# A change to a kernel

A Trainium2 kernel in raw Bass. Each change is traced through the code before it is run; then its result is given, and at the end why.

## The inputs

The reference program's inputs, by name, type and shape:

~~~text
L0_attn_x: float32 [2, 1024, 128]
L0_attn_qkv_w: float32 [384, 128]
L0_attn_qkv_b: float32 [384]
L0_attn_out_w: float32 [128, 128]
L0_attn_out_b: float32 [128]
L0_ffn_ln1_weight: float32 [128]
L0_ffn_ln1_bias: float32 [128]
L0_ffn_ln2_weight: float32 [128]
L0_ffn_ln2_bias: float32 [128]
L0_ffn_qkv_weight: float32 [256, 128]
L0_ffn_proj_weight: float32 [128, 128]
L0_ffn_router_weight: float32 [128, 8]
L0_ffn_moe_w1: float32 [8, 128, 512]
L0_ffn_moe_w2: float32 [8, 512, 128]
~~~

## The kernel

This version passes the check below. Parts that the changes do not touch are left out, as marked.

~~~python
from contextlib import ExitStack
import concourse.bass as bass
from concourse import mybir
F32 = mybir.dt.float32
BF16 = mybir.dt.bfloat16
U32 = mybir.dt.uint32
ALU = mybir.AluOpType
ACT = mybir.ActivationFunctionType
AX = mybir.AxisListType
P = 128
S = 2
N = 1024
D = 128
H = 16
DH = D // H
NB = N // P
NT = S * NB
HALF = N // 2
QUARTER = N // 4
RING = 3
TURN_COLS = 32
GROUP = 4
KEPT = 2 * GROUP
SCALE = float(DH) ** -0.5
PARTS = 3
PRODUCTS = PARTS * PARTS * DH
ROW_ALIBI = PRODUCTS
ROW_MAX = ROW_ALIBI + 3 * NB
K_MAX = ROW_MAX
K_EXP = ROW_MAX + PARTS
SLOTS = 4
SAVED = (48, 16, 16, 48)
FIRST = 4
PIECE_BANK = (6, 0, 1, 5, 1, 2, 7, 0)
V_BANK = (2, 7, 6, 0)
TURN_BANK = (4, 5, 3, 4)
W_BANK, LATE_BANK = 3, 1
TC = 4
CHUNKS = NT // TC
LAST = CHUNKS - 1
PER_S = CHUNKS // S
UNITS_C = H // 2
UNITS = CHUNKS * UNITS_C
PAIRS_C = UNITS_C // 2
PAIRS = CHUNKS * PAIRS_C
HALVES = 2 * UNITS
HALVES_C = 2 * UNITS_C
EXPERTS = 8
TOP = 2
CAP = 640
CT = CAP // P
F = 512
FT = F // P
KV = 8
QKV = 256
EPS = 1e-5
LAST_BANKS = (6, 7, 2, 3, 4)
XW = D + 2
TO = D
WEIGHT = D + 1
SMALL_DMAS = 9
WEIGHT_DMAS = 4
FILLS = EXPERTS + TOP * NT // 8
SCATTERS = 4
# ... lines 65 to 67 left out
STAGES = SCATTER3 + 1
ENTRIES = {PROJECT: 1, T1: 1, QKV_MM: 2, ATT_T: 1, PROJECT2: 1, T2: 1, LOGITS: 1, RANK: 1}
AT = (
# ... lines 71 to 77 left out
TAIL = ([(stage, LAST - 1) for stage in range(T2, ROUTE_B + 1)]
# ... lines 79 to 82 left out
def hooks(half):
    for c in range(LAST):
        for stage in range(STAGES):
            if AT[c // PER_S].get(stage, HALVES) == half - HALVES_C * (c + 1):
                yield stage, c
def ring_places():
# ... lines 89 to 98 left out
    for stage, c in TAIL:
        if stage in ENTRIES:
            late[stage, c] = n
            n += ENTRIES[stage]
    return exps, late
EXP_PLACE, LATE_PLACE = ring_places()
def head_of(m, e):
    u = m % UNITS_C
    return 4 * (u // 2) + 2 * e + u % 2
def loads_by(m):
    return sum(5 + 5 * (k == 0) + (k % UNITS_C < SLOTS) for k in range(m % SLOTS, m + 1, SLOTS))
def body(nc, t):
    with ExitStack() as ctx:
        def sb(name, shape, dt=F32):
            return ctx.enter_context(nc.sbuf_tensor(name, shape, dt))
        def sem(name):
            return ctx.enter_context(nc.semaphore(name))
        ps = ctx.enter_context(nc.psum_tensor("ps", [P, 8, 512], F32))
# ... lines 117 to 121 left out
        before, ones = sb("before", [P, P], BF16), sb("ones", [P, P], BF16)
# ... lines 123 to 129 left out
        bias_qk, bias_q_scaled = sb("bias_qk", [P, 2]), sb("bias_q_scaled", [P, 1])
        parts = sb("parts", [P, 4, PARTS, 512], BF16)
        v_all = sb("v_all", [P, S * H, NB, DH])
        q_stacks = sb("q_stacks", [K_EXP, SLOTS, N], BF16)
# ... lines 134 to 142 left out
        qkv = sb("qkv", [P, NT, QKV])
        x_t = qkv[:, 0:8, :].rearrange("p a n -> p (a n)")
        proj = qkv[:, 8:12, :].rearrange("p (b a) n -> p b (a n)", b=2)
        rest = qkv[:, 12:16, :].rearrange("p (b a) n -> p b (a n)", b=2)
        got = qkv
        heads = sb("heads", [P, 2, 2, 2, QUARTER])
        proj_rest = heads[:].rearrange("p b q k n -> p (b q) (k n)")
        turned = sb("turned", [P, 2, TC * P])
        moved = sb("moved", [P, 2, TC * P])
# ... lines 152 to 187 left out
        w_turned, w_kept = sem("w_turned"), sem("w_kept")
        x_turned, x_kept = sem("x_turned"), [sem(f"x_kept{g}") for g in range(NT // 4)]
        ld_columns, bq_ready, b_added = sem("ld_columns"), sem("bq_ready"), sem("b_added")
        qk_ready, qf_ready, q1_ready, r1_ready, q2_ready, q3_ready = (
            sem("qk_ready"), sem("qf_ready"), sem("q1_ready"), sem("r1_ready"), sem("q2_ready"), sem("q3_ready"))
        rest_left, rest_middle, rest_low = sem("rest_left"), sem("rest_middle"), sem("rest_low")
        rest_saved, first_loaded = sem("rest_saved"), sem("first_loaded")
        parts_saved = [sem(f"parts_saved{b}") for b in range(4)]
        v_ready, v_kept, v_zeros, v_ones = sem("v_ready"), sem("v_kept"), sem("v_zeros"), sem("v_ones")
        loaded = [sem(f"loaded{k}") for k in range(SLOTS)]
# ... lines 198 to 200 left out
        mx_full, mx_used = sem("mx_full"), sem("mx_used")
# ... lines 202 to 224 left out
        h_full, h_kept = sem("h_full"), sem("h_kept")
        y_full, y_kept = sem("y_full"), sem("y_kept")
        tile_full, tile_kept = sem("tile_full"), sem("tile_kept")
        y_sent = [sem(f"y_sent{u}") for u in range(2)]
        fetched = [sem(f"fetched{g}") for g in range(CHUNKS)]
        normed, written = sem("normed"), sem("written")
        q_dram, k_dram, out_dram, max_dram = t["q_dram"], t["k_dram"], t["out_dram"], t["max_dram"]
        xd, yt = t["xd"], t["yt"]
        E_ = EXPERTS
        block = ctx.enter_context(nc.Block())
        def tiles(c):
            return range(TC * c, TC * (c + 1))
        def chunk(c):
            return slice(TC * c, TC * (c + 1))
        def max_pair(k):
            first_bank = RING + 2 * (k % 2)
            return ps[:, first_bank:first_bank + 2, :]
        ps_o = ps[:, 7, 0:QUARTER]
        def turn_of(m):
            return m // SLOTS + 1
        def piece(y):
            s, k = y // 4, y % 4
            return s, (0, 1, 1, 0)[k], (0, 0, 1, 1)[k]
        def first_copies(y, e):
            c, half = piece(y)[1:]
            rows = slice(DH * head_of(0, e), DH * head_of(0, e) + DH)
            for i in range(PARTS):
                to = slice(PARTS * DH * i, PARTS * DH * (i + 1))
                if c == 0:
                    yield (q_stacks[to, 0, HALF * e:HALF * (e + 1)],
                           parts[rows, y, i, :].unsqueeze(1).broadcast_to([DH, PARTS, HALF]))
                else:
                    yield k_stacks[to, 0, e, HALF * half:HALF * (half + 1)], parts[rows, y, :, :]
        def each_expert(eng, body):
            body(0, 0)
            with eng.Fori(0, (E_ - 4) // 2) as turn:
                for u in (1, 2):
                    body(turn * 2 + u, u % 2)
            for e in range(E_ - 3, E_):
                body(e, e % 2)
        def has(e, ahead):
            return not isinstance(e, int) or e + ahead < E_
        @block.sync
        def _(sp):
            for g in range(NT // 4):
                s, blk = 4 * g // NB, 4 * g % NB
                sp.dma_start(x_tok[:, 4 * g:4 * g + 4, :], t["x"][s, blk * P:(blk + 4) * P, :].rearrange(
# ... lines 272 to 277 left out
            sp.dma_start(bias_all[:].rearrange("p h c d -> p (h c d)"),
                         t["qkv_b"].partition_broadcast(P)).then_inc(ld_bias, 16)
            def save(y):
                s, c, half = piece(y)
                cols = slice(half * 512, (half + 1) * 512)
                if c == 0:
                    for b, ready in enumerate((q1_ready, q2_ready, q3_ready)):
                        sp.wait_ge(ready, y + 1)
                        sp.dma_start(q_dram[s, :, b, :, cols], parts[:, y % 4, b, :]).then_inc(parts_saved[y % 4], 16)
                else:
                    sp.wait_ge(q3_ready, y + 1)
                    sp.dma_start(k_dram[s, :, :, :, cols].rearrange("h d p n -> (h d) p n"),
                                 parts[:, y % 4, :, :]).then_inc(parts_saved[y % 4], 16)
            def first_stack(y):
                sp.wait_ge(q3_ready, y + 1)
                for out, src in first_copies(y, 0):
                    sp.dma_start(out, src).then_inc(loaded[0], 16)
            def load_tables(m):
                slot, half, h = m % SLOTS, (m // UNITS_C) % 2, head_of(m, 0)
                sp.dma_start(k_stacks[ROW_ALIBI:ROW_MAX, slot, :, :],
                             t["c_alibi_k"][h:h + 3:2].rearrange("e r n -> r e n")).then_inc(loaded[slot], 16)
                if m % UNITS_C < SLOTS:
                    sp.dma_start(q_stacks[ROW_ALIBI:ROW_MAX, slot, :].rearrange("r (e n) -> r e n", e=2),
                                 t["c_alibi_q"][:, HALF * half:HALF * (half + 1)].unsqueeze(1).broadcast_to(
                                     [ROW_MAX - ROW_ALIBI, 2, HALF])).then_inc(loaded[slot], 16)
            def load_parts(m):
                slot, s, half = m % SLOTS, m // (2 * UNITS_C), (m // UNITS_C) % 2
                for e in range(2):
                    h = head_of(m, e)
                    sp.dma_start(q_stacks[0:PRODUCTS, slot, HALF * e:HALF * (e + 1)],
                                 q_dram[s, h, :, :, HALF * half:HALF * (half + 1)].rearrange(
                                     "p d n -> (p d) n").unsqueeze(1).broadcast_to([PARTS * DH, PARTS, HALF])
                                 ).then_inc(loaded[slot], 16)
                    sp.dma_start(k_stacks[0:PRODUCTS, slot, e, :],
                                 k_dram[s, h].rearrange("d p n -> (d p) n").unsqueeze(0).broadcast_to(
                                     [PARTS, PARTS * DH, N])).then_inc(loaded[slot], 16)
            def load_max(m):
                b = m % 2
                sp.wait_ge(max_swapped, m + 1)
                sp.dma_start(max_dram[b], max_turned[:, b, :]).then_inc(max_saved[b], 16)
                sp.wait_ge(max_saved[b], 16 * (m // 2) + 16)
                sp.dma_start(q_stacks[ROW_MAX:K_EXP, m % SLOTS, :].rearrange("a (i b r) -> a i b r", i=NB, b=4),
                             max_dram[b].rearrange("(b a i) r -> a i b r", b=4, a=4)[0:PARTS]
                             ).then_inc(max_loaded[m % SLOTS], 16)
            def send_out(p):
                sp.wait_ge(o_kept, p + 1)
                sp.dma_start(out_dram[p].rearrange("r a n -> a r n"), out_t[:, p % 2, :]).then_inc(out_sent[p % 2], 16)
            def load_heads(c, first, last):
                for p in range(max(PAIRS_C * c + last - 2, 0), PAIRS_C * c + last):
                    sp.wait_ge(out_sent[p % 2], 16 * (p // 2 + 1))
                rows = slice(P // PAIRS_C * first, P // PAIRS_C * last)
                sp.dma_start(heads[rows, c % 2].rearrange("p q k n -> p (q k n)"),
                             out_dram[PAIRS_C * c + first:PAIRS_C * c + last].rearrange(
                                 "p r (e a) n -> (p r e) (a n)", e=2)).then_inc(heads_loaded, 16)
            for m in range(3):
                load_tables(m)
            for y in range(3):
                first_stack(y)
                save(y)
            for b in range(3):
                sp.wait_ge(parts_saved[b], SAVED[b])
            load_parts(1)
            save(3)
            load_parts(2)
            load_max(0)
            for m in range(UNITS):
                if m % UNITS_C == 1 and m > UNITS_C:
                    load_heads(m // UNITS_C - 1, 0, PAIRS_C)
                if m + 3 < UNITS:
                    if m > 0:
                        sp.wait_ge(ring_full, EXP_PLACE[m - 1, NB - 1, 1] + 1)
                    if m + 3 == UNITS_C:
                        sp.wait_ge(parts_saved[3], SAVED[3])
                    if m + 3 == PER_S * UNITS_C:
                        sp.wait_ge(rest_saved, sum(SAVED))
                    load_tables(m + 3)
                    load_parts(m + 3)
                if m + 1 < UNITS:
                    load_max(m + 1)
                if m % 2 == 0 and m >= 2:
                    send_out(m // 2 - 1)
            load_heads(LAST, 0, PAIRS_C - 1)
            send_out(PAIRS - 1)
            load_heads(LAST, PAIRS_C - 1, PAIRS_C)
            def load_w(e, u):
                one = bass.ds(e, 1)
                sp.dma_start(w1[u][:], t["w1"][one].rearrange("o h f -> (o h) f")).then_inc(w_loaded[u], 16)
                sp.dma_start(w2[u][:], t["w2"][one].rearrange("o (a p) h -> p (o a) h", p=P)).then_inc(w_loaded[u], 16)
            def load_x(e, u):
                sp.dma_start(x_in[u], xd.rearrange("(e a p) w -> e p a w", a=CT, p=P)[bass.ds(e, 1)]
                             .rearrange("o p a w -> (o p) a w")).then_inc(x_loaded[u], 16)
            sp.wait_ge(scattered, 16 * TOP * NT)
            load_x(0, 0)
            load_x(1, 1)
            def body(e, u):
                if has(e, 2):
                    sp.wait_ge(e_kept, e + 1)
                    load_x(e + 2, u)
                    sp.wait_ge(y_full, e + 1)
                    load_w(e + 2, u)
# ... lines 378 to 390 left out
        def _(pool):
            pool.dma_start(distance[:], t["c_distance"]).then_inc(ld_const, 16)
            pool.dma_start(slope_eye[:, 0:4, :], t["c_slope_eye"][0:4].rearrange("h p n -> p h n")).then_inc(ld_const, 16)
            pool.dma_start(k_stacks[ROW_MAX:K_EXP, :, :, :].rearrange("r k e n -> r (k e) n"),
                           t["c_minus"].unsqueeze(1).broadcast_to([PARTS, 2 * SLOTS, N])).then_inc(ld_const, 16)
            pool.dma_start(wo_nat[:], t["out_w"]).then_inc(late_w, 16)
            pool.dma_start(wq_nat[:], t["qkv_w2"].rearrange("(a p) d -> p a d", p=P)).then_inc(late_w, 16)
            pool.dma_start(wp_nat[:], t["proj_w"]).then_inc(late_w, 16)
            pool.memset(v_unit[:], 0.0).then_inc(v_zeros, 1)
            pool.memset(max_parts[:], 0.0).then_inc(v_zeros, 1)
            pool.memset(no_bits[:], 0.0).then_inc(v_zeros, 1)
            pool.wait_ge(v_zeros, 3)
            for k in range(SLOTS):
                r = k % 2
                pool.memset(v_unit[:, k, :, :, 16 + DH * r:16 + DH * (r + 1)], 1.0).then_inc(v_ones, 1)
            pool.wait_ge(v_ones, SLOTS)
            pool.wait_ge(late_w, 48)
            pool.tensor_copy(wo_order[:].rearrange("p (g r e) -> p g r e", g=PAIRS_C, e=2),
                             wo_nat[:].rearrange("p (g e r) -> p g r e", g=PAIRS_C, e=2)).then_inc(wo_ordered, 1)
            for y in range(3):
                pool.wait_ge(q3_ready, y + 1)
                for out, src in first_copies(y, 1):
                    pool.dma_start(out, src).then_inc(first_loaded, 16)
            def split_rest(y):
                s, c, half = piece(y)
                k, b = y - FIRST, y % 4
                cols = slice(half * 512, (half + 1) * 512)
                pool.wait_ge(q1_ready, y + 1)
                if k == 0:
                    pool.wait_ge(q3_ready, FIRST)
                pool.tensor_tensor(rest[:, y % 2, :], proj_rest[:, k, :], parts[:, b, 0, :],
                                   ALU.subtract).then_inc(rest_left, 1)
                pool.wait_ge(rest_left, k + 1)
                pool.tensor_copy(parts[:, b, 1, :], rest[:, y % 2, :]).then_inc(rest_middle, 1)
                pool.wait_ge(rest_middle, k + 1)
                pool.tensor_tensor(parts[:, b, 2, :], rest[:, y % 2, :], parts[:, b, 1, :],
                                   ALU.subtract).then_inc(rest_low, 1)
                pool.wait_ge(rest_low, k + 1)
                if c == 0:
                    for i in range(PARTS):
                        pool.dma_start(q_dram[s, :, i, :, cols], parts[:, b, i, :]).then_inc(rest_saved, 16)
                else:
                    pool.dma_start(k_dram[s, :, :, :, cols].rearrange("h d p n -> (h d) p n"),
                                   parts[:, b, :, :]).then_inc(rest_saved, 16)
            def copy_v(m):
                slot, r, first = m % SLOTS, m % 2, m // (2 * UNITS_C) * H + head_of(m, 0)
                pool.tensor_copy(v_unit[:, slot, :, :, DH * r:DH * (r + 1)],
                                 v_all[:, first:first + 3:2, :, :].rearrange("p e j d -> p j e d")).then_inc(v_copied, 1)
            def split_max(m):
                b = m % 2
                src, rst, out = row_max[:, b, :], max_rest[:, b, :], max_parts[:, b, :]
                pool.wait_ge(mx_used, NB * m + NB)
                if m >= 2:
                    pool.wait_ge(max_swapped, m - 1)
                pool.tensor_tensor(out[:, 0:NB], src, no_bits[:], ALU.add).then_inc(split, 1)
                pool.wait_ge(split, 3 * m + 1)
                pool.tensor_tensor(rst, src, out[:, 0:NB], ALU.subtract).then_inc(split, 1)
                pool.wait_ge(split, 3 * m + 2)
                pool.tensor_tensor(out[:, NB:2 * NB], rst, no_bits[:], ALU.add).then_inc(split, 1)
                pool.wait_ge(split, 3 * m + 3)
                pool.tensor_tensor(out[:, 2 * NB:3 * NB], rst, out[:, NB:2 * NB], ALU.subtract).then_inc(max_split, 1)
            def fetch(m):
                if m < 2:
                    split_rest(6 + m)
                if m == 2:
                    pool.dma_start(out_b[:], t["out_b"].partition_broadcast(P)).then_inc(late_row, 16)
                if m == 4:
                    pool.wait_ge(late_row, 16)
                    pool.wait_ge(x_turned, NT // 4)
                    pool.tensor_tensor(x_tok[:], x_tok[:], out_b[:].unsqueeze(1).broadcast_to([P, NT, D]),
                                       ALU.add).then_inc(b_added, 1)
                if m == 0:
                    pool.memset(ones[:], 1.0)
                    pool.memset(minus_half[:], -0.5).then_inc(half_set, 1)
                    pool.memset(zeros[:], 0.0).then_inc(late_set, 1)
                    pool.memset(blank[:], 0.0).then_inc(late_set, 1)
                    pool.wait_ge(late_set, 2)
                    pool.memset(blank[:, :, TO:TO + 1], float(TOP * NT * P)).then_inc(late_set, 1)
                    with nc.allow_non_contiguous_dma(reason="one value per partition"):
                        for i, n in enumerate(("ln1_w", "ln1_b", "ln2_w", "ln2_b")):
                            pool.dma_start(ln[:, i:i + 1], t[n].rearrange("(d o) -> d o", o=1)).then_inc(small_loaded, 16)
                if m == 1:
                    pool.dma_start(router[:], t["router"]).then_inc(small_loaded, 16)
                    pool.dma_start(before[:], t["c_before"]).then_inc(small_loaded, 16)
                    pool.dma_start(expert_rank[:], t["c_experts"][0].partition_broadcast(P)).then_inc(small_loaded, 16)
                    pool.dma_start(expert_base[:], t["c_experts"][1].partition_broadcast(P)).then_inc(small_loaded, 16)
                    pool.dma_start(to_row[:], t["c_to_row"]).then_inc(small_loaded, 16)
                if m in (2, 3):
                    u = m - 2
                    pool.dma_start(w1[u][:], t["w1"][u]).then_inc(expert_w_loaded, 16)
                    pool.dma_start(w2[u][:], t["w2"][u].rearrange("(a p) h -> p a h", p=P)).then_inc(expert_w_loaded, 16)
                if m == 4:
                    pool.wait_ge(late_set, 3)
                if 4 <= m < 4 + EXPERTS:
                    e = m - 4
                    pool.dma_start(xd[e * CAP:(e + 1) * CAP, :].rearrange("(p a) w -> p (a w)", p=P),
                                   blank[:].rearrange("p a w -> p (a w)")).then_inc(filled, 16)
                i, rows = m - 4 - EXPERTS, 8 * P
                if 0 <= i < TOP * NT * P // rows:
                    pool.dma_start(yt[i * rows:(i + 1) * rows, :].rearrange("(p a) d -> p (a d)", p=P),
                                   zeros[:]).then_inc(filled, 16)
                if m == UNITS_C:
                    pool.wait_ge(small_loaded, 16 * SMALL_DMAS)
                    for k in range(TOP):
                        pool.tensor_copy(row_of[k][:, :, TO], to_row[:, k, :]).then_inc(rows_ready, 1)
            def inverse_root(i, src, c):
                pool.wait_ge(var_ready[src], c + 1)
                if c == 0:
                    pool.wait_ge(half_set, 1)
                pool.tensor_scalar(var_eps[i][:, chunk(c)], mv[src][:, chunk(c), 1], EPS, None,
                                   ALU.add).then_inc(var_raised[i], 1)
                pool.wait_ge(var_raised[i], c + 1)
                pool.tensor_tensor(rstd[i][:, chunk(c)], var_eps[i][:, chunk(c)], minus_half[:],
                                   ALU.pow).then_inc(rstd_ready[i], 1)
            def root_of_normed(c):
                mine = (slice(None), chunk(c))
                for k in range(2):
                    pool.wait_ge(rstd_ready[0] if k == 0 else unit_var, c + 1)
                    pool.tensor_tensor(normed_var[mine], mv[0][:, chunk(c), 1] if k == 0 else normed_var[mine],
                                       rstd[0][mine], ALU.mult).then_inc(unit_var if k == 0 else normed_var_ready, 1)
                pool.wait_ge(normed_var_ready, c + 1)
                pool.tensor_scalar(var_eps[1][mine], normed_var[mine], EPS, None, ALU.add).then_inc(var_raised[1], 1)
                pool.wait_ge(var_raised[1], c + 1)
                pool.tensor_tensor(rstd[1][mine], var_eps[1][mine], minus_half[:], ALU.pow).then_inc(rstd_ready[1], 1)
# ... lines 515 to 549 left out
                    pool.wait_ge(x2_ready, c + 1)
                    pool.tensor_copy(row_of[1][:, chunk(c), 0:D], row_of[0][:, chunk(c), 0:D]).then_inc(rows_ready, 1)
                    pool.wait_ge(hid2_ready, c + 1)
                    pool.tensor_tensor(x_tok[:, chunk(c), :].rearrange("p a d -> p (a d)"),
                                       x_tok[:, chunk(c), :].rearrange("p a d -> p (a d)"),
                                       hid[:, b].rearrange("p a d -> p (a d)"), ALU.add).then_inc(base_ready, 1)
                if SCATTER0 <= stage <= SCATTER3:
                    if stage == SCATTER0:
                        if c == 0:
                            pool.wait_ge(filled, 16 * FILLS)
                        pool.wait_ge(rows_ready, TOP + c + 1)
                        pool.wait_ge(slots_ready, c + 1)
                    first = (stage - SCATTER0) * TOP * TC // SCATTERS
                    for i in range(first, first + TOP * TC // SCATTERS):
                        k, j = i // TC, i % TC
                        pool.indirect_dma_start(
                            out=xd, out_offset=bass.IndirectOffsetOnAxis(ap=slot_u[c][:, k, j:j + 1], axis=0),
                            in_=row_of[k][:, TC * c + j, :], in_offset=None, bounds_check=E_ * CAP - 1,
                            oob_is_err=False).then_inc(scattered, 16)
            pool.wait_ge(v_kept, 2)
            copy_v(0)
            copy_v(1)
            copy_v(2)
            split_rest(4)
            pool.dma_start(slope_eye[:, 4:H, :], t["c_slope_eye"][4:H].rearrange("h p n -> p h n")).then_inc(ld_slopes, 16)
            split_max(0)
            split_rest(5)
            split_max(1)
            for m in range(UNITS):
                for stage, c in hooks(2 * m):
                    late(stage, c)
                if m + 3 < UNITS:
                    if m > 0:
                        pool.wait_ge(pv_done, NB * m)
                    copy_v(m + 3)
                fetch(m)
                for stage, c in hooks(2 * m + 1):
                    late(stage, c)
                if m + 2 < UNITS:
                    split_max(m + 2)
            for stage, c in TAIL:
                late(stage, c)
            def body(e, u):
                for a in range(CT):
                    if e == E_ - 1:
                        pool.wait_ge(tile_kept, a + 1)
                    elif a == 0:
                        pool.wait_ge(y_kept, e + 1)
                    pool.indirect_dma_start(
                        out=yt, out_offset=bass.IndirectOffsetOnAxis(ap=y_to[u][:, a:a + 1], axis=0),
                        in_=y_out[u][:, a, :], in_offset=None, bounds_check=TOP * NT * P - 1,
                        oob_is_err=False).then_inc(y_sent[u], 16)
# ... lines 602 to 606 left out
        def _(pe):
            def turn_tokens(g):
                pe.wait_ge(ld_x[g], 16)
                for j in range(4):
                    mm = pe.transpose(ps[:, TURN_BANK[g], j * P:(j + 1) * P], x_tok[:, 4 * g + j, :], ident[:])
                mm.then_inc(x_turned, 1)
            def project(y):
                s, c, half = piece(y)
                g = s * 2 + half
                pe.matmul(ps[:, PIECE_BANK[y], :], w_t[:, c, :], x_t[:, g * 512:(g + 1) * 512],
                          start=True, stop=True).then_inc(qk_ready, 1)
            def project_v(g):
                for j in range(4):
                    tile = 4 * g + j
                    mm = pe.matmul(ps[:, V_BANK[g], j * P:(j + 1) * P], x_t[:, tile * P:(tile + 1) * P], w_t[:, 2, :],
                                   start=True, stop=True)
                mm.then_inc(v_ready, 1)
            pe.wait_ge(ld_w, 32)
            for a in range(3):
                mm = pe.transpose(ps[:, W_BANK, a * P:(a + 1) * P], w_nat[:, a, :], ident[:])
            mm.then_inc(w_turned, 1)
            turn_tokens(0)
            turn_tokens(1)
            pe.wait_ge(w_kept, 3)
            pe.wait_ge(x_kept[0], 1)
            project(0)
            project(1)
            pe.wait_ge(x_kept[1], 1)
            project(2)
            project_v(0)
            project_v(1)
            turn_tokens(2)
            turn_tokens(3)
            project(3)
            pe.wait_ge(qf_ready, 2)
            pe.wait_ge(x_kept[2], 1)
            project_v(2)
            pe.wait_ge(x_kept[3], 1)
            project_v(3)
            def first_work(i):
                if i in (1, 2, 3, 4):
                    y = FIRST + i - 1
                    if y == 4:
                        pe.wait_ge(qf_ready, 3)
                    if y in (5, 6, 7):
                        pe.wait_ge(v_kept, (1, 2, 4)[y - 5])
                    project(y)
                if i == 5:
                    pe.wait_ge(late_w, 48)
                    pe.wait_ge(wo_ordered, 1)
                    pe.wait_ge(qf_ready, 5)
                    pe.transpose(ps[:, LATE_BANK, 0:P], wo_order[:], ident[:])
                    for a in range(2):
                        pe.transpose(ps[:, LATE_BANK, (1 + a) * P:(2 + a) * P], wq_nat[:, a, :], ident[:])
                    pe.transpose(ps[:, LATE_BANK, 3 * P:4 * P], wp_nat[:], ident[:]).then_inc(late_turned, 1)
            def scores(out, lhs, rhs, m, e, blk, on_diagonal):
                mm = pe.matmul(out, lhs, rhs, start=True, stop=not on_diagonal)
                if on_diagonal:
                    a = P * (blk % 4)
                    mm = pe.matmul(out[:, a:a + P], slope_eye[:, head_of(m, e), :], distance[:], start=False, stop=True)
                return mm
            def max_half(m, i, h):
                k, slot, e = NB * m + i, m % SLOTS, i // 4
                if h == 0 and k >= 2:
                    pe.wait_ge(mx_used, k - 1)
                mm = scores(max_pair(k)[:, h, :], q_stacks[0:K_MAX, slot, P * i:P * (i + 1)],
                            k_stacks[0:K_MAX, slot, e, HALF * h:HALF * (h + 1)], m, e, i, (m // UNITS_C) % 2 == h)
                if h == 1:
                    mm.then_inc(mx_full, 1)
            def ring_bank(n):
                if n >= RING:
                    pe.wait_ge(ring_read, n - RING + 1)
                return ps[:, n % RING, :]
            def exp_half(m, j, e):
                slot = m % SLOTS
                scores(ring_bank(EXP_PLACE[m, j, e]), k_stacks[0:K_EXP, slot, e, P * j:P * (j + 1)],
                       q_stacks[0:K_EXP, slot, HALF * e:HALF * (e + 1)], m, e, j,
                       (m // UNITS_C) % 2 == j // 4).then_inc(ring_full, 1)
# ... lines 685 to 697 left out
            def late(stage, c):
                if stage not in ENTRIES:
                    return
                b, n = c % 2, LATE_PLACE[stage, c]
                if stage == PROJECT:
# ... lines 703 to 721 left out
                if stage == ATT_T:
                    if c < PER_S:
                        mm = pe.matmul(ring_bank(n), wv_t[:], turned[:, b, :], start=True, stop=True)
                    else:
                        pe.wait_ge(att_ready, c - PER_S + 1)
                        out = ring_bank(n)
# ... lines 728 to 759 left out
            pe.wait_ge(ld_const, 16 * 3)
            pe.wait_ge(x_kept[3], 1)
            for m in range(2):
                pe.wait_ge(loaded[m], 16 * loads_by(m))
                for i in range(NB):
                    if m == 0 and i == GROUP:
                        pe.wait_ge(first_loaded, 16 * 3 * PARTS)
                    if m == 0 and i == 1:
                        pe.wait_ge(qf_ready, 4)
# ... lines 769 to 797 left out
            def turn_x(e, u):
                pe.wait_ge(x_loaded[u], (e // 2 + 1) * 16 if isinstance(e, int) else (e - u) * 8 + 16)
                if not (isinstance(e, int) and e < 1):
                    pe.wait_ge(e_kept, e)
                for a in range(CT):
                    mm = pe.transpose(ps[:, a // 4, (a % 4) * P:(a % 4 + 1) * P], x_in[u][:, a, 0:D], ident[:])
                mm.then_inc(e_turned, 1)
            def up(e, u):
                pe.wait_ge(e_kept, e + 1)
                if not (isinstance(e, int) and e < 2):
                    pe.wait_ge(w_loaded[u], e // 2 * 32 if isinstance(e, int) else (e - u) * 16)
                for f in range(FT):
                    if not (isinstance(e, int) and e == 0 and f < 2):
                        pe.wait_ge(h_kept, e * FT + (f - 1))
                    for h in range(2):
                        mm = pe.matmul(ps[:, 2 + 2 * (f % 2) + h, 0:CAP // 2], w1[u][:, f * P:(f + 1) * P],
                                       x_in_t[u][:, h * CAP // 2:(h + 1) * CAP // 2], start=True, stop=True)
                    mm.then_inc(h_full, 1)
            def down(e, u):
                if not (isinstance(e, int) and e < 1):
                    pe.wait_ge(y_kept, e)
                for f in range(FT):
                    pe.wait_ge(h_kept, e * FT + (f + 1))
                    for a in range(CT):
                        mm = pe.matmul(ps[:, 6 + a // 4, (a % 4) * P:(a % 4 + 1) * P],
                                       act_t[u][:, f, a * P:(a + 1) * P], w2[u][:, f, :],
                                       start=(f == 0 and a % 4 == 0), stop=(f == FT - 1 and a in (3, CT - 1)))
                mm.then_inc(y_full, 1)
# ... lines 826 to 829 left out
            def down_last(e, u):
                pe.wait_ge(h_kept, e * FT + FT)
                pe.wait_ge(y_kept, e)
                for a in range(CT):
                    for f in range(FT):
                        mm = pe.matmul(ps[:, LAST_BANKS[a], 0:P], act_t[u][:, f, a * P:(a + 1) * P], w2[u][:, f, :],
                                       start=(f == 0), stop=(f == FT - 1))
                    mm.then_inc(tile_full, 1)
            def body(e, u):
                if has(e, 1):
                    turn_x(e + 1, 1 - u)
                if isinstance(e, int) and e == E_ - 1:
                    down_last(e, u)
                    return
                down(e, u)
                if has(e, 1):
                    up(e + 1, 1 - u)
            each_expert(pe, body)
        @block.scalar
        def _(act):
            act.dma_start(ident[:], t["c_ident"]).then_inc(ld_w, 16)
            act.dma_start(w_nat[:], t["qkv_w"].rearrange("(a p) d -> p a d", p=P)).then_inc(ld_w, 16)
            act.wait_ge(x_turned, 1)
            act.copy(x_t[:, 0:512], ps[:, TURN_BANK[0], :]).then_inc(x_kept[0], 1)
            def project(y):
                c, b = piece(y)[1], y % 2
                out = proj[:, b, :] if y < FIRST else proj_rest[:, y - FIRST, :]
                act.wait_ge(qk_ready, y + 1)
                if 2 <= y < FIRST:
                    act.wait_ge(r1_ready, y - 1)
                act.activation(out, ps[:, PIECE_BANK[y], :], ACT.Identity,
                               bias=(bias_q_scaled[:, 0:1] if c == 0 else bias_qk[:, 1:2]),
                               scale=(SCALE if c == 0 else 1.0)).then_inc(qf_ready, 1)
                act.wait_ge(qf_ready, y + 1)
                if y >= 4:
                    act.wait_ge(parts_saved[y % 4], SAVED[y % 4])
                act.copy(parts[:, y % 4, 0, :], out).then_inc(q1_ready, 1)
            def second_part(y):
                act.wait_ge(r1_ready, y + 1)
                act.copy(parts[:, y % 4, 1, :], rest[:, y % 2, :]).then_inc(q2_ready, 1)
            act.wait_ge(bq_ready, 1)
            project(0)
            project(1)
            second_part(0)
            project(2)
            second_part(1)
            second_part(2)
            project(3)
            second_part(3)
            act.wait_ge(loaded[0], 16 * loads_by(0))
            act.wait_ge(first_loaded, 16 * 3 * PARTS)
            for y in range(FIRST, 8):
                project(y)
            act.wait_ge(late_turned, 1)
            act.copy(wo_t[:], ps[:, LATE_BANK, 0:P]).then_inc(late_kept, 1)
            act.copy(wq_t[:], ps[:, LATE_BANK, P:3 * P]).then_inc(late_kept, 1)
            act.copy(wp_t[:], ps[:, LATE_BANK, 3 * P:4 * P]).then_inc(late_kept, 1)
            for r in range(2):
                act.copy(wv_t[:].rearrange("p (g r d) -> p g r d", g=KV, r=2)[:, :, r],
                         ps[:, LATE_BANK, P:3 * P].rearrange("p (g c) -> p g c", g=KV)[:, :, 24:32]
                         ).then_inc(late_kept, 1)
            def exponent(m, j, e):
                n, k = EXP_PLACE[m, j, e], NB * m + j
                act.wait_ge(ring_full, n + 1)
                if e == 0 and k >= KEPT:
                    act.wait_ge(pv_done, k - KEPT + 1)
                act.activation(probs[:, k % KEPT, HALF * e:HALF * (e + 1)], ps[:, n % RING, :],
                               ACT.Exp).then_inc(ring_read, 1)
            def keep_out(p):
                act.wait_ge(pv_done, NB * (2 * p + 2))
                if p >= 2:
                    act.wait_ge(out_sent[p % 2], 16 * (p // 2))
                act.copy(out_t[:, p % 2, :], ps_o).then_inc(o_kept, 1)
            def late(stage, c):
                b = c % 2
# ... lines 905 to 916 left out
                if stage not in ENTRIES:
                    return
                n = LATE_PLACE[stage, c]
                act.wait_ge(ring_full, n + 1)
                bank = ps[:, n % RING, :]
                if stage in (PROJECT, PROJECT2):
                    act.copy(moved[:, b, :], bank).then_inc(ring_read, 1)
                if stage == T1:
                    if c == 0:
# ... lines 926 to 928 left out
                if stage == QKV_MM:
                    for h in range(2):
                        act.wait_ge(ring_full, n + h + 1)
                        act.copy(qkv[:, TC * c + 2 * h:TC * c + 2 * h + 2, :].rearrange("p b n -> p (b n)"),
                                 ps[:, (n + h) % RING, :]).then_inc(ring_read, 1)
                if stage == ATT_T:
                    act.copy(turned[:, b, :], bank).then_inc(ring_read, 1)
                if stage == T2:
                    act.activation(turned[:, b, :], bank, ACT.Identity, bias=ln[:, 3:4],
                                   scale=ln[:, 2:3]).then_inc(ring_read, 1)
                if stage == LOGITS:
                    act.copy(logit_in[:].rearrange("p a e -> p (a e)"), bank[:, 0:TC * EXPERTS]).then_inc(ring_read, 1)
                if stage == RANK:
                    act.copy(rank[:], bank[:, 0:TC * EXPERTS]).then_inc(ring_read, 1)
            for m in range(UNITS):
                for j in range(NB):
# ... lines 945 to 954 left out
            def body(e, u):
                for f in range(FT):
                    act.wait_ge(h_full, e * FT + (f + 1))
                    if not (isinstance(e, int) and e < 2) and f == 0:
                        act.wait_ge(y_full, e - 1)
                    act.activation(act_t[u][:, f, :].rearrange("p (h n) -> p h n", h=2),
                                   ps[:, 2 + 2 * (f % 2):4 + 2 * (f % 2), 0:CAP // 2],
                                   ACT.Gelu).then_inc(h_kept, 1)
# ... lines 963 to 974 left out
        def _(dve):
            dve.wait_ge(w_turned, 1)
            for c in range(3):
                dve.tensor_copy(w_t[:, c, :].rearrange("p (h d) -> p h d", h=H),
                                ps[:, W_BANK, 0:3 * D].rearrange("p (h c d) -> p c h d", h=H, c=3)[:, c]
                                ).then_inc(w_kept, 1)
            def keep_turned(g):
                dve.wait_ge(x_turned, g + 1)
                dve.tensor_copy(x_t[:, g * 512:(g + 1) * 512], ps[:, TURN_BANK[g], :]).then_inc(x_kept[g], 1)
            keep_turned(1)
            dve.wait_ge(ld_columns, 32)
            dve.tensor_scalar(bias_q_scaled[:], bias_qk[:, 0:1], SCALE, None, ALU.mult).then_inc(bq_ready, 1)
            def third_part(y):
                dve.wait_ge(q2_ready, y + 1)
                dve.wait_ge(r1_ready, y + 1)
                dve.tensor_tensor(parts[:, y % 4, 2, :], rest[:, y % 2, :], parts[:, y % 4, 1, :],
                                  ALU.subtract).then_inc(q3_ready, 1)
            def second_left(y):
                dve.wait_ge(q1_ready, y + 1)
                if y >= 2:
                    dve.wait_ge(q3_ready, y - 1)
                dve.tensor_tensor(rest[:, y % 2, :], proj[:, y % 2, :], parts[:, y % 4, 0, :],
                                  ALU.subtract).then_inc(r1_ready, 1)
            def keep_v(g):
                s, blk = g // 2, 4 * (g % 2)
                dve.wait_ge(v_ready, g + 1)
                for a in range(4):
                    last = dve.tensor_tensor(
                        v_all[:, s * H:(s + 1) * H, blk + a, :],
                        ps[:, V_BANK[g], a * P:(a + 1) * P].rearrange("p (h d) -> p h d", h=H),
                        bias_all[:, :, 2, :], ALU.add)
                last.then_inc(v_kept, 1)
            for y in range(3):
                second_left(y)
                if y >= 1:
                    third_part(y - 1)
            third_part(2)
            keep_turned(2)
            dve.wait_ge(ld_bias, 16)
            keep_v(0)
            keep_turned(3)
            second_left(3)
            keep_v(1)
            third_part(3)
            keep_v(2)
            keep_v(3)
            def reduce_row(m, i):
                k = NB * m + i
                dve.wait_ge(mx_full, k + 1)
                dve.tensor_reduce(row_max[:, m % 2, i:i + 1], max_pair(k).rearrange("p a n -> p (a n)"),
                                  AX.X, ALU.max).then_inc(mx_used, 1)
            def swap_max(m):
                b = m % 2
                dve.wait_ge(max_split, m + 1)
                if m >= 2:
                    dve.wait_ge(max_saved[b], 16 * (m // 2))
                dve.transpose(max_turned[:, b, :], max_parts[:, b, :]).then_inc(max_swapped, 1)
            n = [0]
            def done(ins):
                n[0] += 1
                ins.then_inc(chain, 1)
                dve.wait_ge(chain, n[0])
            def norm_stats(i, src, c):
                for j in range(TC):
                    last = dve.bn_stats(stats[:, j, :], src[:, j, :])
                done(last)
                for j, a in enumerate(tiles(c)):
                    last = dve.bn_aggr(mv[i][:, a, :], stats[:, j, :])
                last.then_inc(var_ready[i], 1)
            def head_cols(first_tile, lo):
                return qkv[:, first_tile:first_tile + TC, :].rearrange("p b (g c) -> p b g c", g=KV)[:, :, :, lo:lo + DH]
            def query_head(a, pos, r):
                return a[:, :, pos, :].rearrange("p b (g r d) -> p b r g d", g=KV, r=2)[:, :, r]
            def top_one(k, left):
                bc = lambda a: a[:].unsqueeze(2).broadcast_to([P, TC, EXPERTS])
                order = expert_rank[:].rearrange("p (a e) -> p a e", e=EXPERTS)
                done(dve.tensor_reduce(top[k][:], left[:], AX.X, ALU.max))
                done(dve.tensor_tensor(cand[:], left[:], bc(top[k]), ALU.is_equal))
                done(dve.tensor_tensor(cand[:], cand[:], order, ALU.mult))
                done(dve.tensor_reduce(best[:], cand[:], AX.X, ALU.max))
                done(dve.tensor_tensor(hot[k], order, bc(best), ALU.is_equal))
# ... lines 1056 to 1165 left out
            def keep_x(e, u):
                dve.wait_ge(e_turned, e + 1)
                if not (isinstance(e, int) and e < 2):
                    dve.wait_ge(h_full, e * FT - FT)
                    dve.wait_ge(y_kept, e - 1)
                dve.tensor_copy(columns[u][:], x_in[u][:, :, TO:XW])
                dve.tensor_scalar(x_in_t[u], ps[:, 0:2, :].rearrange("p a n -> p (a n)")[:, 0:CAP],
                                  ln[:, 2:3], ln[:, 3:4], ALU.mult, ALU.add).then_inc(e_kept, 1)
            def keep_y(e, u):
                dve.wait_ge(y_full, e + 1)
                if not (isinstance(e, int) and e < 2):
                    dve.wait_ge(y_sent[u], (e - u) * (16 * CT // 2))
                dve.wait_ge(e_kept, e + 1)
                dve.tensor_copy(y_to[u][:], columns[u][:, :, 0])
                for a in range(CT):
                    last = dve.tensor_scalar(y_out[u][:, a, :], ps[:, 6 + a // 4, (a % 4) * P:(a % 4 + 1) * P],
                                             columns[u][:, a, 1:2], None, ALU.mult)
                last.then_inc(y_kept, 1)
# ... lines 1184 to 1216 left out
def constants():
    import numpy as np
    def bf16_bits(a):
        return (np.asarray(a, np.float32).view(np.uint32) >> 16).astype(np.uint16)
    n = np.arange(N)
    lo, hi = n % P, n // P * P
# ... lines 1223 to 1229 left out
    distance = -np.abs(np.arange(P)[:, None] - np.arange(P)[None, :])
    rows, cols = np.arange(P)[:, None], np.arange(P)[None, :]
    experts_ = np.arange(EXPERTS)
    return {
        "c_ident": eye.astype(np.float32),
        "c_alibi_q": bf16_bits(alibi_q),
        "c_alibi_k": bf16_bits(alibi_k),
        "c_minus": bf16_bits(-np.ones((PARTS, N))),
        "c_slope_eye": bf16_bits(slope[:, None, None] * eye[None]),
        "c_distance": bf16_bits(distance),
        "c_before": bf16_bits(rows < cols),
        "c_experts": np.stack([np.tile(EXPERTS - experts_, TC),
                               np.tile(CAP * experts_ - EXPERTS * CAP, TC)]).astype(np.float32),
# ... lines 1243 to 1245 left out
def program(nc, t):
    t["q_dram"] = nc.dram_tensor("q_dram", [S, H, PARTS, DH, N], BF16).ap()
    t["k_dram"] = nc.dram_tensor("k_dram", [S, H, DH, PARTS, N], BF16).ap()
    t["out_dram"] = nc.dram_tensor("out_dram", [PAIRS, 2 * DH, 8, QUARTER], F32).ap()
    t["max_dram"] = nc.dram_tensor("max_dram", [2, P, TURN_COLS], BF16).ap()
    t["xd"] = nc.dram_tensor("xd", [EXPERTS * CAP, XW], F32).ap()
    t["yt"] = nc.dram_tensor("yt", [TOP * NT * P, D], F32).ap()
    body(nc, t)
NAMES = {
# ... lines 1255 to 1259 left out
def kernel(**inputs):
# ... lines 1261 to 1266 left out
    for short, value in {**named, **constants()}.items():
        a = _np.ascontiguousarray(value)
        arrays[f"in_{short}"] = a
        ap = nc.dram_tensor(f"in_{short}", a.shape, mybir.dt.from_np(a.dtype), kind="ExternalInput").ap()
        t[short] = ap.bitcast(BF16) if a.dtype == _np.uint16 else ap
    t["out"] = nc.dram_tensor("out_0", [S, N, D], F32, kind="ExternalOutput").ap()
    program(nc, t)
    return _run(nc, [arrays], core_ids=[0]).results[0]["out_0"]
~~~

## The check

Each version is built for the chip and then run in the instruction-level simulator with its race detector on. The run must end, and the outputs must be finite and agree with the reference within bounds. A version can fail by a data race, a semaphore race, a deadlock, NaN or inf, wrong values, a read of memory that it has not written, or a refusal by the build. The simulator fills memory that was never written with NaN and refuses most reads of bytes that still belong to an earlier tile. The race detector takes semaphore waits and drains, with what follows from them, as order. Queue order serves between TensorE's matmuls and transposes, except in the row-tile case below; on another engine it does not order a compute instruction's write after an earlier compute instruction's read, whatever the distance. It also counts as data races, when nothing orders them, two engines on one PSUM bank and 32-partition quadrant, reads included; two matmuls from different row tiles of one tiling mode into one bank and quadrant; and two Pool instructions in which different Q7 cores both read or both write the same 16 partitions, the cores being counted from each operand's start partition. A wait on an engine's compute instruction covers its earlier compute instructions. Most reads of SBUF or PSUM bytes last written under another tensor's name are refused, padding included.

## Change 1, to the kernel above

~~~diff
--- before.py
+++ after.py
@@ -30,7 +30,7 @@
 K_EXP = ROW_MAX + PARTS
 SLOTS = 4
 SAVED = (48, 16, 16, 48)
-FIRST = 4
+FIRST = 3
 PIECE_BANK = (6, 0, 1, 5, 1, 2, 7, 0)
 V_BANK = (2, 7, 6, 0)
 TURN_BANK = (4, 5, 3, 4)
@@ -245,6 +245,8 @@
         def piece(y):
             s, k = y // 4, y % 4
             return s, (0, 1, 1, 0)[k], (0, 0, 1, 1)[k]
+        def late_piece(y):
+            return proj[:, 1, :] if y == FIRST else proj_rest[:, y - FIRST - 1, :]
         def first_copies(y, e):
             c, half = piece(y)[1:]
             rows = slice(DH * head_of(0, e), DH * head_of(0, e) + DH)
@@ -337,7 +339,6 @@
             for b in range(3):
                 sp.wait_ge(parts_saved[b], SAVED[b])
             load_parts(1)
-            save(3)
             load_parts(2)
             load_max(0)
             for m in range(UNITS):
@@ -349,7 +350,7 @@
                     if m + 3 == UNITS_C:
                         sp.wait_ge(parts_saved[3], SAVED[3])
                     if m + 3 == PER_S * UNITS_C:
-                        sp.wait_ge(rest_saved, sum(SAVED))
+                        sp.wait_ge(rest_saved, 16 * sum(1 if piece(y)[1] else PARTS for y in range(4, 8)))
                     load_tables(m + 3)
                     load_parts(m + 3)
                 if m + 1 < UNITS:
@@ -418,7 +419,7 @@
                 pool.wait_ge(q1_ready, y + 1)
                 if k == 0:
                     pool.wait_ge(q3_ready, FIRST)
-                pool.tensor_tensor(rest[:, y % 2, :], proj_rest[:, k, :], parts[:, b, 0, :],
+                pool.tensor_tensor(rest[:, y % 2, :], late_piece(y), parts[:, b, 0, :],
                                    ALU.subtract).then_inc(rest_left, 1)
                 pool.wait_ge(rest_left, k + 1)
                 pool.tensor_copy(parts[:, b, 1, :], rest[:, y % 2, :]).then_inc(rest_middle, 1)
@@ -426,12 +427,13 @@
                 pool.tensor_tensor(parts[:, b, 2, :], rest[:, y % 2, :], parts[:, b, 1, :],
                                    ALU.subtract).then_inc(rest_low, 1)
                 pool.wait_ge(rest_low, k + 1)
+                saved = parts_saved[b] if y == FIRST else rest_saved
                 if c == 0:
                     for i in range(PARTS):
-                        pool.dma_start(q_dram[s, :, i, :, cols], parts[:, b, i, :]).then_inc(rest_saved, 16)
+                        pool.dma_start(q_dram[s, :, i, :, cols], parts[:, b, i, :]).then_inc(saved, 16)
                 else:
                     pool.dma_start(k_dram[s, :, :, :, cols].rearrange("h d p n -> (h d) p n"),
-                                   parts[:, b, :, :]).then_inc(rest_saved, 16)
+                                   parts[:, b, :, :]).then_inc(saved, 16)
             def copy_v(m):
                 slot, r, first = m % SLOTS, m % 2, m // (2 * UNITS_C) * H + head_of(m, 0)
                 pool.tensor_copy(v_unit[:, slot, :, :, DH * r:DH * (r + 1)],
@@ -450,8 +452,8 @@
                 pool.wait_ge(split, 3 * m + 3)
                 pool.tensor_tensor(out[:, 2 * NB:3 * NB], rst, out[:, NB:2 * NB], ALU.subtract).then_inc(max_split, 1)
             def fetch(m):
-                if m < 2:
-                    split_rest(6 + m)
+                if m < 3:
+                    split_rest(5 + m)
                 if m == 2:
                     pool.dma_start(out_b[:], t["out_b"].partition_broadcast(P)).then_inc(late_row, 16)
                 if m == 4:
@@ -570,10 +572,10 @@
             copy_v(0)
             copy_v(1)
             copy_v(2)
-            split_rest(4)
+            split_rest(3)
             pool.dma_start(slope_eye[:, 4:H, :], t["c_slope_eye"][4:H].rearrange("h p n -> p h n")).then_inc(ld_slopes, 16)
             split_max(0)
-            split_rest(5)
+            split_rest(4)
             split_max(1)
             for m in range(UNITS):
                 for stage, c in hooks(2 * m):
@@ -853,9 +855,9 @@
             act.copy(x_t[:, 0:512], ps[:, TURN_BANK[0], :]).then_inc(x_kept[0], 1)
             def project(y):
                 c, b = piece(y)[1], y % 2
-                out = proj[:, b, :] if y < FIRST else proj_rest[:, y - FIRST, :]
+                out = late_piece(y) if y >= FIRST else proj[:, b, :]
                 act.wait_ge(qk_ready, y + 1)
-                if 2 <= y < FIRST:
+                if y in (2, 3):
                     act.wait_ge(r1_ready, y - 1)
                 act.activation(out, ps[:, PIECE_BANK[y], :], ACT.Identity,
                                bias=(bias_q_scaled[:, 0:1] if c == 0 else bias_qk[:, 1:2]),
@@ -874,11 +876,13 @@
             project(2)
             second_part(1)
             second_part(2)
+            for g in range(2, 4):
+                act.wait_ge(x_turned, g + 1)
+                act.copy(x_t[:, g * 512:(g + 1) * 512], ps[:, TURN_BANK[g], :]).then_inc(x_kept[g], 1)
             project(3)
-            second_part(3)
             act.wait_ge(loaded[0], 16 * loads_by(0))
             act.wait_ge(first_loaded, 16 * 3 * PARTS)
-            for y in range(FIRST, 8):
+            for y in range(4, 8):
                 project(y)
             act.wait_ge(late_turned, 1)
             act.copy(wo_t[:], ps[:, LATE_BANK, 0:P]).then_inc(late_kept, 1)
@@ -1004,20 +1008,14 @@
                         ps[:, V_BANK[g], a * P:(a + 1) * P].rearrange("p (h d) -> p h d", h=H),
                         bias_all[:, :, 2, :], ALU.add)
                 last.then_inc(v_kept, 1)
-            for y in range(3):
+            for y in range(FIRST):
                 second_left(y)
                 if y >= 1:
                     third_part(y - 1)
-            third_part(2)
-            keep_turned(2)
+            third_part(FIRST - 1)
             dve.wait_ge(ld_bias, 16)
-            keep_v(0)
-            keep_turned(3)
-            second_left(3)
-            keep_v(1)
-            third_part(3)
-            keep_v(2)
-            keep_v(3)
+            for g in range(4):
+                keep_v(g)
             def reduce_row(m, i):
                 k = NB * m + i
                 dve.wait_ge(mx_full, k + 1)
~~~

### Trace

1. The diff, hunk by hunk.
 - `FIRST` goes from 4 to 3. Every printed use of the name moves with it.
 - `late_piece(y)` is new: `proj[:, 1, :]` for y=3, otherwise `proj_rest[:, y - 4, :]`.
 - SP drops `save(3)`, and the `rest_saved` target is recomputed.
 - Pool `split_rest` reads `late_piece(y)`, and piece 3 increments `parts_saved[3]` instead of `rest_saved`.
 - `fetch` splits pieces 5, 6, 7 for m=0, 1, 2. The Pool prologue splits 3 and 4.
 - Act `project` chooses its output by `late_piece`, and the r1 wait becomes `y in (2, 3)`.
 - Act takes over the copies of `x_t` groups 2 and 3, drops `second_part(3)`, and loops `range(4, 8)`.
 - DVE drops `keep_turned(2)`, `keep_turned(3)`, `second_left(3)` and `third_part(3)`.
 - The hunks jump from Pool (old line 570) to Act (old line 853) with the same offset of +2, so the tensor engine's block between them has the same text as before.

2. `rest_saved`. The pieces y=4..7 have c = 0, 1, 1, 0, so the DMA counts are 3, 1, 1, 3, which is 8, or 128. `sum(SAVED)` is 48+16+16+48 = 128. The target is unchanged, and piece 3 adds nothing to this semaphore.

3. `parts_saved[3]`. Piece 3 has c=0, so three DMAs of 16 give 48. The waits are `SAVED[3]` = 48 on SP at m+3 == UNITS_C and on Act in `project(7)`. No other printed increment of `parts_saved[3]` remains once `save(3)` is gone, so 48 means that all three landed.

4. Does piece 3's split on Pool meet its inputs and buffers? `split_rest(3)` has k=0 and b=3. It waits `q1_ready` >= 4, which follows Act's `act.copy(parts[:, 3, 0, :], out)`, and that copy comes after `act.wait_ge(qf_ready, 4)`, so `proj[:, 1, :]` is written. It then waits `q3_ready` >= 3. That covers DVE's `third_part(1)`, the last reader of `rest[:, 1, :]`. Also `proj[:, 1, :]` held piece 1, and Act waits `r1_ready` >= 2 before overwriting it. Those bytes are ordered.

5. The later splits: y=4 has k=1, up to y=7 with k=4. The `rest_left`, `rest_middle` and `rest_low` waits are k+1 and the increments run 1..5 in Pool order, so the counts agree. `late_piece(7)` is `proj_rest[:, 3, :]`, within its four rows. For y=4, `rest[:, 0, :]` was last read by `third_part(2)`, covered by `q3_ready` >= 3, which Pool has already waited for.

6. Act's new copies. Act waits `x_turned` >= 3 and reads bank `TURN_BANK[2]` = 3, then `x_turned` >= 4 and bank 4. The tensor engine issues `turn_tokens(2)` and `turn_tokens(3)` after `project_v(1)`, which needs only `x_kept[1]`, kept on DVE by `keep_turned(1)`. Act's earlier items need `qk_ready` 3 and DVE's r1 values, all produced before. No cycle appears there. Bank 4 was read by Act's first copy, and the tensor engine had waited `x_kept[0]` before writing it again. PSUM to SBUF is legal for ScalarE.

7. Now the tensor engine's uses of `FIRST`. The prologue still holds `project(0)`, `project(1)`, `project(2)`, `project(3)`. Then `first_work(i)` has `if i in (1, 2, 3, 4):` and `y = FIRST + i - 1`. With FIRST=4 this gave 4, 5, 6, 7. With FIRST=3 it gives 3, 4, 5, 6. Is piece 3 then projected twice and piece 7 never? Only these two places in the printed text call the tensor engine's `project`; the caller of `first_work` is left out (lines 769 to 797), but the mapping from i to y is printed. Yes: the issued sequence is 0, 1, 2, 3, 3, 4, 5, 6.

8. The effect on `qk_ready`. Each `project` increments it once, so the values are:
 - 1..4 for pieces 0..3
 - 5 for the second piece 3 (bank 5)
 - 6 for piece 4 (bank 1)
 - 7 for piece 5 (bank 2)
 - 8 for piece 6 (bank 7)

 Act's `project(y)` does `act.wait_ge(qk_ready, y + 1)`. For y=4 the value 5 suffices, and that is the second piece 3 in bank 5, while Act reads `PIECE_BANK[4]` = bank 1.

9. Does anything else hold Act's read of bank 1 apart from the tensor engine's write of piece 4 there? Before the loop Act waits on `loaded[0]` and `first_loaded`, which are DMAs of the first three pieces' stacks. Before its write the tensor engine waits `if y == 4: pe.wait_ge(qf_ready, 3)`, which only covers Act's reading of piece 2. The read of piece 4 would raise `qf_ready` to 5, and the printed wait for 5 comes only at i == 5. So ScalarE reads bank 1 on all partitions while TensorE may write it, with no order either way. The Trainium skill's page on PSUM says that two engines on one bank and quadrant at once is a collision that the hardware does not arbitrate. Here it is the very bytes too.

10. The same slip repeats. Act's `project(5)` waits for 6, which is piece 4, and reads bank 2 while the tensor engine writes piece 5 there, waiting only for `v_kept` >= 1. Act's `project(6)` waits for 7 and reads bank 7 against the write of piece 6. Act's `project(7)` waits for 8 and reads bank 0, where the last printed writer before the ring is `project_v(3)`, so it takes values of V instead of piece 7.

11. The second piece 3 also writes bank 5, which `max_pair` for odd k takes (banks 5 and 6). Whether `first_work(1)` sits before or after `max_half(0, 1, ...)` lies in the left-out lines. If after, it overwrites scores that DVE reduces once `mx_full` is met. This is not needed for the finding.

12. Could a hang come first? `qk_ready` still reaches 8, Act's largest wait. The i == 5 wait for `qf_ready` 5 is met by Act's `project(4)`. The printed `v_kept` waits are 1 and 2 and DVE counts to 4. No printed cycle stops progress. Could it be a semaphore race? Only the tensor engine raises `qk_ready`, in its own order, so the wait is met by a definite increment, merely the wrong one.

13. Could unwritten memory be read first? Bank 1 holds piece 2 from the prologue, so an early read is finite and written.

14. Weighing. The split chain, the counts and the x copies hold. The tensor engine's `y = FIRST + i - 1` shifts by one against Act's `range(4, 8)`, so Act's read of bank 1 for piece 4 is unordered with the matmul that writes it. That lack of order stands on every schedule. Wrong values from piece 7 would come later. The forecast is a data race on PSUM bank 1.

Verdict before the run: it fails with a data race (chance of passing: 3 in 100).

### Result

The version failed with a data race.

~~~text
PsumBankConflict: PSUM bank conflict (core 0): DVE READ(ps) and the earlier PE WRITE(ps) both use PSUM bank 5, partitions 0-31, and nothing orders them: the earlier instruction is PE instruction #46 and engine DVE is only synchronized with PE instructions through #45.
Prior Instruction I-1445 :  PE Matmult out=[dt.float32@ps_set+2560:[[4096, 128], [1, 512]]] in=[dt.float32@qkv_set+512:[[4096, 128], [1, 512]], dt.float32@w_t_set:[[384, 128], [1, 128]]] start_tensor_calc=True stop_tensor_calc=True tile_size=(128, 128) tile_position=(0, 0)  update:S[qk_ready]++1
Current Instruction I-7314 : DVE TensorReduce wait:S[mx_full]>=2 out=[dt.float32@row_max_set+1:[[16, 128], [1, 1]]] in=[dt.float32@ps_set+2560:[[4096, 128], [1, 1024]]] op=AluOpType.max axis=AxisListType.X  update:S[mx_used]++1
~~~

## Trying a fix

Steps 7 and 11 found it: PE #46, the matmul into ps offset 2560 (bank 5, x_t group 1), is the second piece 3 from `y = FIRST + i - 1`. DVE's `mx_full` >= 2 covers only through #45. `first_work` must issue pieces 4 to 7, leaving bank 5 alone.

~~~diff
--- before.py
+++ after.py
@@ -648,5 +648,5 @@
             def first_work(i):
                 if i in (1, 2, 3, 4):
-                    y = FIRST + i - 1
+                    y = FIRST + i
                     if y == 4:
                         pe.wait_ge(qf_ready, 3)
~~~

With FIRST = 3, i from 1 to 4 gives pieces 4 to 7 in banks 1, 2, 7 and 0, behind the waits for `qf_ready` 3 and `v_kept` 1, 2 and 4. `qk_ready` counts 5 to 8 then match Act's reads, and bank 5 is not rewritten. The remaining risk is a second fault in left-out waits around the moved x copies or Pool's later splits; the printed counts and buffer reuse hold, so a pass is likely. Chance of passing: 90 in 100.

The patched version passed the check.

The run confirms that `y = FIRST + i` suffices for the check; the patched version was not run on a chip. It cures the fault: pieces 4 to 7 are each projected once and bank 5 is left to the scores. The calls of `first_work` are among the left-out lines, so that it runs once for each i from 1 to 4 is inferred. No wait is added and nothing of the change is given up. The unordered reads of banks 1, 2 and 7 that the trace derived were never reported by a run. The printed code shows no other place to mend.

## Why change 1 failed

The deciding rule is the check's: two engines on one PSUM bank and 32-partition quadrant need an order between them, and here a semaphore wait covers only what came up to the increment it counts. Before the change the same line was protected by `FIRST = 4`, which made `FIRST + i - 1` start at piece 4.

A chip would be harmed (not run): the Trainium skill's page on PSUM says that such a collision is not arbitrated, the repeated projection can overwrite scores before they are reduced, and by the code piece 7 is never projected.

The trace in hindsight. Step 7 decided it, with the issued sequence 0, 1, 2, 3, 3, 4, 5, 6.

Step 14 is false in "The forecast is a data race on PSUM bank 1": the reported pair is on bank 5, the place that step 11 set aside as "not needed for the finding".

Step 11 rested on left-out lines, and the message settles its doubt. The prologue issues 39 matmuls and transposes, and i=0 and i=1 of m=0 add three each because of the diagonal, which makes 45. The second piece 3 comes directly after those scores.

The pairs on banks 1, 2 and 7 in steps 9 and 10 and the stale bank 0 follow from the printed counts, but no run shows them. In the patched version `qk_ready` value y + 1 again belongs to piece y. The recounted 48, 128 and 8 hold.

To carry over. When a constant that marks where one phase hands over to another is changed, recompute every index built from it on every engine, including engines the diff does not touch. Then check that each piece is produced once and that its semaphore value still belongs to it.
